# A change to a kernel

A Trainium2 kernel in raw Bass for eight cores. Each change is traced through the code before it is run; then its result is given, and at the end why.

## The inputs

From the reference program:

~~~python
kernel_name = 'mk_prb_d1_jaxref_1024_361a39'
def setup_inputs(seed: int = 0):
    np.random.seed(seed)
    _w = jnp.asarray
    def _L0_attn_setup():
        import jax, jax.numpy as jnp
        import numpy as np
        D_MODEL = 1024
        D_STATE = 128
        BATCH = 8
        SEQ = 4096
        key = jax.random.key(seed)
        ks = jax.random.split(key, 10)
        s = 0.1
        return {'x': jax.random.normal(ks[0], (BATCH, SEQ, D_MODEL), dtype=jnp.float32), 'Wi': jax.random.normal(ks[1], (D_STATE, D_MODEL), dtype=jnp.float32) * 0.02, 'bi': jnp.zeros((D_STATE,), dtype=jnp.float32), 'Ws': jax.random.normal(ks[2], (D_STATE, D_MODEL), dtype=jnp.float32) * 0.02, 'bs': jnp.zeros((D_STATE,), dtype=jnp.float32), 'Wo': jax.random.normal(ks[3], (D_MODEL, D_STATE), dtype=jnp.float32) * 0.02, 'bo': jnp.zeros((D_MODEL,), dtype=jnp.float32), 'A': jax.random.normal(ks[4], (D_STATE, D_STATE), dtype=jnp.float32) * s, 'B': jax.random.normal(ks[5], (D_STATE, D_STATE), dtype=jnp.float32) * s, 'C': jax.random.normal(ks[6], (D_STATE, D_STATE), dtype=jnp.float32) * s}
    _L0_attn_in = _L0_attn_setup()
    def _L0_ffn_setup():
        import jax, jax.numpy as jnp
        import numpy as np
        B, S, H, E, I, K = (2, 2048, 1024, 8, 1024, 2)
        ALPHA, LIMIT = (1.702, 7.0)
        key = jax.random.key(seed)
        ks = jax.random.split(key, 5)
        sc = 0.02
        return {'hidden_states': jax.random.normal(ks[0], (B, S, H), jnp.float32), 'router_weight': jax.random.normal(ks[1], (H, E), jnp.float32) * sc, 'gate_up_proj': jax.random.normal(ks[2], (E, H, 2 * I), jnp.float32) * sc, 'gate_up_proj_bias': jnp.zeros((E, 2 * I), jnp.float32), 'down_proj': jax.random.normal(ks[3], (E, I, H), jnp.float32) * sc, 'down_proj_bias': jnp.zeros((E, H), jnp.float32)}
    _L0_ffn_in = _L0_ffn_setup()
    _d = {
        "L0_attn_x": _L0_attn_in["x"],
        "L0_attn_Wi": _L0_attn_in["Wi"],
        "L0_attn_bi": _L0_attn_in["bi"],
        "L0_attn_Ws": _L0_attn_in["Ws"],
        "L0_attn_bs": _L0_attn_in["bs"],
        "L0_attn_Wo": _L0_attn_in["Wo"],
        "L0_attn_bo": _L0_attn_in["bo"],
        "L0_attn_A": _L0_attn_in["A"],
        "L0_attn_B": _L0_attn_in["B"],
        "L0_attn_C": _L0_attn_in["C"],
        "L0_ffn_router_weight": _L0_ffn_in["router_weight"],
        "L0_ffn_gate_up_proj": _L0_ffn_in["gate_up_proj"],
        "L0_ffn_gate_up_proj_bias": _L0_ffn_in["gate_up_proj_bias"],
        "L0_ffn_down_proj": _L0_ffn_in["down_proj"],
        "L0_ffn_down_proj_bias": _L0_ffn_in["down_proj_bias"],
    }
    _x0 = _d["L0_attn_x"]
    _d["L0_attn_x"] = jax.random.normal(jax.random.fold_in(jax.random.key(seed), 1), (2, 8192, 1024), dtype=_x0.dtype)
    del _x0
    return _d
~~~

## The kernel

This version passes the check below. Parts that the changes do not touch are left out, as marked.

~~~python
import numpy as np
import concourse.bass as bass
import concourse.mybir as mybir
from contextlib import ExitStack
from concourse.bass_utils import run_bass_kernel_spmd
F32 = mybir.dt.float32
BF16 = mybir.dt.bfloat16
I32 = mybir.dt.int32
U32 = mybir.dt.uint32
AX = mybir.AxisListType.X
ALU = mybir.AluOpType
ACT = mybir.ActivationFunctionType
DM = 1024
NTOK = 2048
W = 128
LCH = 32
NCH = NTOK // LCH
WCH = 96
WOFF = W - WCH
NSTEP = WCH + LCH
TW = W + NTOK
NDC = DM // 128
NT = NTOK // 128
# ... lines 24 to 28 left out
NB = 39
GR = 3
NG = NB // GR
NR = 3
GUS = 2 * NI * NDC
GH = GUS // 2
# ... lines 35 to 44 stand in the diff
        self.engine = engine
        self.values = {}
    def inc(self, ins, sem):
        self.values[sem.name] = self.values.get(sem.name, 0) + 1
        ins.then_inc(sem, 1)
        return sem, self.values[sem.name]
    def after(self, mark):
        self.engine.wait_ge(mark[0], mark[1])
def build_nc():
    nc = bass.Bass("TRN2", target_bir_lowering=False)
    def din(name, shape):
        return nc.dram_tensor(name, shape, F32, kind="ExternalInput").ap()
    d_xm = din("xm", [NTOK, DM])
    d_xw = din("xw", [W, DM])
    d_dmask = din("dmask", [128, 1])
    d_eye = din("eye", [128, 128])
    d_AT = din("AT", [128, 128])
    d_BT = din("BT", [128, 128])
    d_CT = din("CT", [128, 128])
    d_WiT = din("WiT", [128, NDC, 128])
    d_WsT = din("WsT", [128, NDC, 128])
    d_WoT = din("WoT", [128, DM])
    d_Wr = din("Wr", [128, NDC, 8])
    d_bi = din("bi", [128, 1])
    d_bs = din("bs", [128, 1])
# ... lines 70 to 81 stand in the diff
    wgu_at = -(-nc.sbuf_base // 32) * 32
    wd_at = wgu_at + 2 * NR * GUS
    with ExitStack() as es:
        def sb(name, shape, dt):
            return es.enter_context(nc.sbuf_tensor(name, shape, dt))
        def ps(name, shape, dt):
            return es.enter_context(nc.psum_tensor(name, shape, dt))
        def sem(name):
            return es.enter_context(nc.semaphore(name))
        wgu = sb("wgu", [128, NR * GUS], BF16)
        wd = sb("wd", [128, NR * DNS], BF16)
        xg = sb("xg", [128, GR, DM], BF16)
        mix = sb("mix", [128, 13 * 512], BF16)
        actT = sb("actT", [128, GR, DM], BF16)
        zbuf = sb("zbuf", [128, 3, DM], BF16)
        SPb = sb("SPb", [128, 1 + TW], BF16)
        Dt = sb("Dt", [128, TW + LCH], BF16)
        G = sb("G", [128, NTOK], BF16)
# ... lines 100 to 104 left out
        sI16 = sb("sI16", [128, 128], BF16)
        sI32 = sb("sI32", [128, 128], F32)
        sWoT = sb("sWoT", [128, DM], BF16)
        sWr = sb("sWr", [128, NDC, 8], BF16)
        sbi = sb("sbi", [128, 1], F32)
        sbs = sb("sbs", [128, 1], F32)
        brow = sb("brow", [56, 2 * NI], BF16)
        sdm = sb("sdm", [128, 1], F32)
# ... lines 113 to 119 stand in the diff
        epst = sb("epst", [128, 1], F32)
        ohm = sb("ohm", [128, NT, 8], BF16)
# ... lines 122 to 128 stand in the diff
        lx0 = sb("lx0", [128, NG, NR], U32)
        lx1 = sb("lx1", [128, NG, NR], U32)
        lxd = sb("lxd", [128, NG, NR], U32)
        pgu = [ps("pg0", [128, 512], F32), ps("pu0", [128, 512], F32),
               ps("pg1", [128, 512], F32), ps("pu1", [128, 512], F32)]
        py = [ps("py0", [128, 512], F32), ps("py1", [128, 512], F32)]
        ptr = ps("ptr", [128, 1024], BF16)
        pch = ps("pch", [128, 512], F32)
# ... lines 137 to 141 left out
        tmpi = wd[:, 2 * DNS + TW:3 * DNS].bitcast(I32)
        def tm(lo, shape, of=tmp):
            n = 1
            for k in shape:
                n *= k
            names = "abc"[:len(shape)]
            flat = of[:, lo:lo + n]
            if len(shape) == 1:
                return flat
            return flat.rearrange("p (%s) -> p %s" % (" ".join(names), " ".join(names)),
                                  **{x: k for x, k in zip(names, shape)})
        r8 = [tm(128 * i, [NT, 8]) for i in range(3)]
        oh = tm(384, [2, NT, 8])
        smask = tm(640, [8, NT])
        m12 = tm(768, [4, NT])
        wk = tm(832, [2, NT])
        slot = tm(864, [2, NT])
        slotp = tm(896, [2, NT])
        sloti = tm(928, [2, NT], tmpi)
# ... lines 161 to 166 stand in the diff
        gexp = tm(2144, [NG, 9])
        gev = tm(2272, [NG, 9])
        lis = tm(2400, [NG, NR])
        bsrc = tm(2144, [136])
        brest = tm(2304, [136])
# ... lines 172 to 174 left out
        xT = mix[:, 3584:3584 + GR * DM].rearrange("p (i f) -> p i f", f=DM)
        ohp = mix[:, 0:4096].rearrange("p (k t f) -> p k t f", k=2, f=128)
        eqb = mix[:, 4096:4096 + 32 * NB].rearrange("p (i b) -> p i b", b=NB)
        rmap = wgu[:, GUS:GUS + 32 * NB * 4].rearrange("p (i b v) -> p i b v", b=NB, v=4)
        sWiT = actT[:, 0].rearrange("p (d f) -> p d f", f=128)
        sWsT = actT[:, 1].rearrange("p (d f) -> p d f", f=128)
        sdbo = brow[0:11, 0:DM]
        sgub = brow[32:56, :]
        ys_bf = SPb[:, 0:NTOK]
        w11 = Dt[0:11, 0:NTOK]
        pxt = [ptr[:], py[1][:].bitcast(BF16)]
        plog = pgu[3][:, 0:128].rearrange("p (t e) -> p t e", e=8)
        prank = py[0][:, 0:128].rearrange("p (t e) -> p t e", e=8)
        ptot = py[0][:, 128:256].rearrange("p (t e) -> p t e", e=8)
        pmap = pgu[2][:, 0:NB * 4].rearrange("p (b v) -> p b v", v=4)
        def XN(t):
            return xg[:, 0] if t == NT else wgu[:, t * DM:(t + 1) * DM]
        def XR(t):
            at = (t // 4) * GUS + (t % 4) * 2 * DM if t < 12 else GH + (t - 12) * 2 * DM
            return wgu[:, at:at + 2 * DM].bitcast(F32)
# ... lines 195 to 200 stand in the diff
        s_wr = sem("s_wr")
        s_proj = sem("s_proj")
        s_const = sem("s_const")
        s_late = sem("s_late")
        s_x = [sem("s_x%d" % i) for i in range(NT + 1)]
# ... lines 206 to 216 left out
        s_z = [sem("s_z%d" % i) for i in range(3)]
        s_zr = [sem("s_zr%d" % i) for i in range(8)]
        s_y = sem("s_y")
# ... lines 220 to 225 left out
        s_map = sem("s_map")
        s_gu = sem("s_gu")
        s_ta = sem("s_ta")
        s_dn = sem("s_dn")
        s_tx = sem("s_tx")
# ... lines 231 to 236 stand in the diff
        s_u = sem("s_u")
        s_sp = sem("s_sp")
        s_sigw = sem("s_sigw")
        s_ae = sem("s_ae")
        s_sig = sem("s_sig")
        s_yev = sem("s_yev")
        s_step = sem("s_step")
        s_w11 = sem("s_w11")
        s_ys = sem("s_ys")
        s_v = sem("s_v")
# ... lines 247 to 254 left out
        s_idx = sem("s_idx")
        s_tab = sem("s_tab")
        s_lx = sem("s_lx")
        s_wtm = sem("s_wtm")
        s_gate = sem("s_gate")
        s_up = sem("s_up")
        s_tw = sem("s_tw")
# ... lines 262 to 267 stand in the diff
        XND = 16 * NT // 2
# ... lines 269 to 275 stand in the diff
            for dst, src in [(sWiT, d_WiT), (sWsT, d_WsT), (sbi[:], d_bi), (sbs[:], d_bs)]:
                g.dma_start(dst, src).then_inc(s_proj, 16)
            for dst, src in [(sAT[:], d_AT), (sBT[:], d_BT), (sCT[:], d_CT), (sdm[:], d_dmask),
                             (stri[:], d_tri), (rc[:], d_rc), (sI32[:], d_eye)]:
                g.dma_start(dst, src).then_inc(s_const, 16)
            g.wait_ge(s_x[NT], 16)
            g.dma_start(wd[:, 0:DNS], d_Wd[0:128, :]).then_inc(s_wd, 16)
            g.dma_start(sWoT[:], d_WoT).then_inc(s_late, 16)
            g.dma_start(brow[0:8, 0:DM], d_dbr).then_inc(s_late, 16)
            g.wait_ge(s_xnd[0], XND)
            g.wait_ge(s_xt, NT // 2)
            g.dma_start(wgu[:, 0:GH], d_W0[0:128, :]).then_inc(s_w0, 16)
            g.wait_ge(s_xnd[1], XND)
            g.wait_ge(s_xt, NT)
# ... lines 290 to 296 stand in the diff
                g.indirect_dma_start(out=xg[:, j % GR], out_offset=None, in_=d_xn,
                                     in_offset=bass.IndirectOffsetOnAxis(ap=gidx[:, j:j + 1], axis=0),
                                     bounds_check=last_token, oob_is_err=True).then_inc(s_xg[j % GR], 16)
            def load(dst, src, index, k, arrived):
                for place in range(1 if k == 0 else 0, NR):
                    g.indirect_dma_start(out=dst(place), out_offset=None, in_=src,
                                         in_offset=bass.IndirectOffsetOnAxis(ap=index[:, k, place:place + 1], axis=0),
                                         bounds_check=last_weight, oob_is_err=False).then_inc(arrived, 16)
            def load0(k):
# ... lines 306 to 308 left out
                else:
                    g.wait_ge(s_gu, 6 * k - 3)
                load(lambda p: wgu[:, p * GUS:p * GUS + GH], d_W0, lx0, k, s_l0)
            def load1(k):
                if k > 0:
                    g.wait_ge(s_gu, 6 * k)
# ... lines 315 to 321 left out
                load(lambda p: wd[:, p * DNS:(p + 1) * DNS], d_Wd, lxd, k, s_ld)
            gather(0)
            load0(0)
            gather(1)
# ... lines 326 to 347 stand in the diff
            for t in range(NT):
                s.dma_start(X(t), d_xm[t * 128:(t + 1) * 128, :]).then_inc(s_x[t], 16)
            s.dma_start(X(NT), d_xw[:, :]).then_inc(s_x[NT], 16)
            s.wait_ge(s_split, 3)
            for k in range(3):
                s.dma_start(d_gub[k], bpart[:, k, 0:128]).then_inc(s_bout, 16)
                s.dma_start(d_bo[k], bpart[:, k, 128:136]).then_inc(s_bout, 16)
# ... lines 355 to 377 stand in the diff
            def load_offset(name, table, top):
                reg = t.alloc_register(name)
                t.reg_load(reg, table)
                return reg, t.snap(reg, donate=True, min_val=0, max_val=2 * top,
                                   guaranteed_mod_val=0, out_of_modulus=1024)
            def ring_matmul(out, lhs, tile, at, value, o, start, stop):
                rhs = tile[:, bass.ds((value + 2 * o) // 2, 512)]
                ins = t.matmul(out, lhs, rhs, start=start, stop=stop, skip_group_check=True)
                t.free_register(lowered.lower(rhs.offset * 2 + at))
                return ins
            def x_transposes(tc):
# ... lines 389 to 393 left out
                for dc in range(NDC):
                    ins = t.transpose(pxt[tc % 2][:, dc * 128:(dc + 1) * 128],
                                      XN(tc)[:, dc * 128:(dc + 1) * 128], sI16[:])
                ins.then_inc(s_xt, 1)
            def logits(tc):
# ... lines 399 to 401 left out
                for dc in range(NDC):
                    ins = t.matmul(plog[:, tc, :], xfm[:, tc % 8, dc, :], sWr[:, dc, :],
                                   start=(dc == 0), stop=(dc == NDC - 1), skip_group_check=True)
                ins.then_inc(s_log, 1)
            def u_and_sp(q):
# ... lines 407 to 414 left out
                for dc in range(NDC):
                    ins = t.matmul(pgu[0][:, 0:n], sWiT[:, dc, :], xfm[:, c0:c0 + nt, dc, :],
                                   start=(dc == 0), stop=(dc == NDC - 1))
# ... lines 418 to 420 left out
                for dc in range(NDC):
                    ins = t.matmul(pgu[1][:, 0:n], sWsT[:, dc, :], xfm[:, c0:c0 + nt, dc, :],
                                   start=(dc == 0), stop=(dc == NDC - 1))
                ins.then_inc(s_ms, 1)
            def D_rows(q):
                n = 512 if q < 4 else 128
                c0 = W + 512 * q if q < 4 else 0
                bank = pgu[2 - 2 * (q % 2)]
# ... lines 429 to 433 left out
                elif q >= 2:
                    t.wait_ge(s_D, q - 1)
                t.matmul(bank[:, 0:n], sAT[:], SPb[:, c0:c0 + n],
                         start=True, stop=False, skip_group_check=True)
                t.matmul(bank[:, 0:n], sBT[:], u_bf[:, c0:c0 + n],
                         start=False, stop=True, skip_group_check=True).then_inc(s_md, 1)
# ... lines 440 to 449 left out
            def chain(n):
                if n == 0:
                    t.wait_ge(s_D, 5)
                else:
                    t.wait_ge(s_step, n)
                if n % 8 == 0:
                    b0 = WOFF + n
                    inj = Dt[:, b0:b0 + NTOK].rearrange("p (c l) -> p l c", l=LCH)[:, 0:8, :]
                    t.matmul(pch[:].rearrange("p (l c) -> p l c", c=NCH), sI16[:], inj,
                             start=True, stop=False, skip_group_check=True)
                if n == 0:
                    rhs = gz[:]
                elif n <= WCH:
                    rhs = gw[:, ((n - 1) % 2) * NCH:((n - 1) % 2) * NCH + NCH]
                else:
                    rhs = G[:, n - 1 - WCH:NTOK:LCH]
                t.matmul(pch[:, (n % 8) * NCH:(n % 8 + 1) * NCH], sAT[:], rhs,
                         start=False, stop=True, skip_group_check=True).then_inc(s_mstep, 1)
            for n in range(PRE[0]):
                chain(n)
            t.wait_ge(s_cnt, 1)
            t.matmul(py[0][:, 128:256], ones[:], ohm[:].rearrange("p t e -> p (t e)"),
                     start=True, stop=True, skip_group_check=True)
            t.matmul(py[0][:, 0:128], stri[:, 0], ohm[:].rearrange("p t e -> p (t e)"),
                     start=True, stop=True, skip_group_check=True).then_inc(s_rank, 1)
            for n in range(PRE[0], PRE[0] + PRE[1]):
                chain(n)
            for i in range(2 * NT):
                if i % NT == 0:
                    t.wait_ge(s_ohp, 2 + 2 * (i // NT))
                ins = t.matmul(pgu[2][:, 0:NB * 4], ohp[:, i // NT, i % NT, :],
# ... lines 481 to 483 left out
            def bank_free(k, turn):
                if turn > 0 and TURNS[turn - 1] >= 6 and k == NG - 1:
# ... lines 486 to 488 left out
                elif TURNS[turn - 1] < 6:
# ... lines 490 to 492 left out
            def x_group(k, i):
# ... lines 494 to 496 left out
                elif i == 0:
# ... lines 498 to 500 left out
                for q in range(NDC):
                    ins = t.transpose(ptr[:, q * 128:(q + 1) * 128], xg[:, i, q * 128:(q + 1) * 128], sI16[:])
                ins.then_inc(s_tx, 1)
            def act_group(k, u):
                bank_free(k, TURNS.index(u))
                t.wait_ge(s_act, 6 * k + u + 1)
                for q in range(4):
# ... lines 508 to 519 stand in the diff
                    else:
# ... lines 521 to 528 stand in the diff
                    else:
                        t.wait_ge(s_w11, q)
# ... lines 531 to 554 stand in the diff
                h, i = divmod(u, GR)
                j = GR * k + i
                n = 6 * k + u
                if i == 0:
# ... lines 559 to 567 left out
                pg, pu = pgu[2 * (n % 2)], pgu[2 * (n % 2) + 1]
                oe = ohe[32:56, j:j + 1].to_broadcast([24, 128])
                t.matmul(pg[:], oe, sgub[:, h * 512:(h + 1) * 512],
                         start=True, stop=False, skip_group_check=True)
                t.matmul(pu[:], oe, sgub[:, NI + h * 512:NI + (h + 1) * 512],
                         start=True, stop=False, skip_group_check=True)
                for dc in range(NDC):
                    o = h * GH + dc * 1024
                    lhs = xT[:, i, dc * 128:(dc + 1) * 128]
                    ring_matmul(pg[:], lhs, wgu, wgu_at, at, o, False, dc == NDC - 1)
                    ins = ring_matmul(pu[:], lhs, wgu, wgu_at, at, o + 512, False, dc == NDC - 1)
# ... lines 579 to 587 stand in the diff
                unit = 6 + i
                if i == 0:
                    if k == 0:
                        t.wait_ge(s_wd, 16)
                    t.wait_ge(s_ld, 16 * (2 + NR * k))
                reg, at = load_offset("dn%d" % j, rgt[0:1, 1, j:j + 1], (NR - 1) * DNS)
                for n in range(2):
                    if j > 0:
                        t.wait_ge(s_yev, 2 * j - 1 + n)
                    for ic in range(NDC):
                        if n == 0 and ic % 4 == 0:
                            t.wait_ge(s_ae, 6 * k + i + 1 + 3 * (ic // 4))
                        ins = ring_matmul(py[n][:], actT[:, i, ic * 128:(ic + 1) * 128], wd, wd_at, at,
# ... lines 601 to 608 stand in the diff
                        x_group(k + 1, i)
                t.free_register(reg)
            for n in range(PRE[0] + PRE[1], NPRE):
                chain(n)
            t.wait_ge(s_tab, 3)
            t.wait_ge(s_bias, 32)
            for i in range(GR):
                x_group(0, i)
            for k in range(NG):
                for u in range(6):
# ... lines 619 to 624 stand in the diff
        def _(v):
            c = Count(v)
            v.memset(gz[:], 0.0).then_inc(s_init, 1)
            v.memset(epst[:], EPS).then_inc(s_init, 1)
# ... lines 629 to 636 left out
            def moments(tc):
                b = tc % 2
                v.wait_ge(s_x[tc], 16)
# ... lines 640 to 645 left out
            def normalize(tc):
# ... lines 647 to 650 left out
                c.inc(v.tensor_scalar(XN(tc), X(tc), mv[:, b, 0:1], sd[:, b, 1:2],
                                      ALU.subtract, ALU.mult), s_xn)
# ... lines 653 to 669 left out
            down8 = rc[:, 78:86].unsqueeze(1).to_broadcast([128, NT, 8])
            def bc8(a):
                return a.unsqueeze(2).to_broadcast([128, NT, 8])
            def one_hot(k, src, best):
                m = c.inc(v.reduce_max(m12[:, best], src, AX), s_v)
                c.after(m)
                m = c.inc(v.tensor_tensor(r8[1], src, bc8(m12[:, best]), ALU.is_equal), s_v)
# ... lines 677 to 681 left out
                return c.inc(v.tensor_tensor(oh[:, k], r8[2], bc8(m12[:, 2]), ALU.is_equal), s_v)
# ... lines 683 to 686 left out
            m = c.inc(v.scalar_tensor_tensor(r8[0], oh[:, 0], -1e30, plog, ALU.mult, ALU.add), s_v)
# ... lines 688 to 699 left out
            m = c.inc(v.tensor_tensor_scan(r8[0].rearrange("p t e -> p (t e)"),
                                           smask.rearrange("p e t -> p (e t)"),
                                           r8[1].rearrange("p t e -> p (t e)"), 0.0, ALU.mult, ALU.add), s_v)
            c.after(m)
            m = c.inc(v.tensor_tensor(cmpk, cum[:, :, NT - 1:NT].to_broadcast([128, 8, 15]),
                                      rc[:, 94:109].unsqueeze(1).to_broadcast([128, 8, 15]), ALU.is_gt), s_v)
# ... lines 706 to 709 left out
            m = c.inc(v.tensor_scalar(ex8[:, 1, 0:8], ex8[:, 0, 0:8], 1.0, None, ALU.add), s_v)
            c.after(m)
            m = c.inc(v.tensor_tensor_scan(ex8[:, 3, 0:8], rc[:, 86:94], ex8[:, 1, 0:8], 0.0,
                                           ALU.mult, ALU.add), s_v)
# ... lines 714 to 717 left out
            m = c.inc(v.scalar_tensor_tensor(r8[1], first.unsqueeze(1).to_broadcast([128, NT, 8]), 128.0,
                                             r8[2], ALU.mult, ALU.add), s_v)
# ... lines 720 to 722 left out
            m = c.inc(v.tensor_mul(r8[1], r8[0], oh[:, 0]), s_v)
            m2 = c.inc(v.tensor_mul(r8[2], r8[0], oh[:, 1]), s_v)
            c.after(m)
            c.inc(v.reduce_sum(slot[:, 0], r8[1], AX), s_v)
# ... lines 727 to 745 stand in the diff
            mw = c.inc(v.tensor_sub(vals[:, :, :, 3], wk, vals[:, :, :, 2]), s_v)
            c.after(m)
            slot32 = slot.rearrange("p k t -> p (k t)")
            m = c.inc(v.tensor_tensor(eqb, rc[:, 39:78].unsqueeze(1).to_broadcast([128, 32, NB]),
                                      slot32.unsqueeze(2).to_broadcast([128, 32, NB]), ALU.is_equal), s_v)
            c.after(m)
            c.after(mw)
            for k in range(2):
                c.inc(v.tensor_tensor(ohp[:, k], stri[:, 1].unsqueeze(1).to_broadcast([128, NT, 128]),
                                      slotp[:, k].unsqueeze(2).to_broadcast([128, NT, 128]),
                                      ALU.is_equal), s_ohp)
                sl = slice(k * NT, (k + 1) * NT)
                c.inc(v.tensor_mul(rmap[:, sl], eqb[:, sl].unsqueeze(3).to_broadcast([128, NT, NB, 4]),
                                   vals[:, k].unsqueeze(2).to_broadcast([128, NT, NB, 4])), s_ohp)
            iob = rc[:, 0:39]
            m = c.inc(v.tensor_tensor(ge[:, :, 0:8], iob.unsqueeze(2).to_broadcast([128, NB, 8]),
                                      first.unsqueeze(1).to_broadcast([128, NB, 8]), ALU.is_ge), s_v)
            c.after(m)
            m = c.inc(v.reduce_sum(fj[:, 0], ge[:, :, 0:8], AX), s_v)
            c.after(m)
            c.inc(v.tensor_scalar(ohe[32:56], fj[32:56, 0], rc[32:56, 160:161], None, ALU.is_equal), s_tab)
            def ring(dst, lo):
                m = c.inc(v.tensor_mul(li24, ge[:, :, 0:8],
                                       rc[:, lo:lo + 8].unsqueeze(1).to_broadcast([128, NB, 8])), s_v)
                c.after(m)
                m = c.inc(v.reduce_sum(fj[:, 1 + dst], li24, AX), s_v)
                c.after(m)
                return c.inc(v.tensor_copy(rgt[:, dst], fj[:, 1 + dst]), s_tab)
            m = ring(0, 109)
            c.after(m)
            ring(1, 117)
# ... lines 777 to 787 stand in the diff
            c.after(m2)
            c.inc(v.tensor_add(wtm[:, :, 0:8], r8[0], r8[1]), s_wtm)
            grp = ex8[:, 0, 0:8]
            old = ex8[:, 3, 0:8]
            many = tm(1664, [8, 13])
            m = c.inc(v.tensor_tensor(many, first.unsqueeze(2).to_broadcast([128, 8, 13]),
                                      rc[:, 135:148].unsqueeze(1).to_broadcast([128, 8, 13]), ALU.is_ge), s_v)
# ... lines 795 to 797 left out
            m = c.inc(v.tensor_tensor(many, ex8[:, 2, 0:8].unsqueeze(2).to_broadcast([128, 8, 13]),
                                      rc[:, 134:147].unsqueeze(1).to_broadcast([128, 8, 13]), ALU.is_gt), s_v)
# ... lines 800 to 802 left out
            def load_index(dst, due):
                m = c.inc(v.tensor_tensor(ex8[:, 1, 0:8], due, old, ALU.max), s_v)
                c.after(m)
                m = c.inc(v.tensor_tensor(gexp, rc[:, 0:NG].unsqueeze(2).to_broadcast([128, NG, 9]),
                                          ex8[:, 1, 0:9].unsqueeze(1).to_broadcast([128, NG, 9]),
                                          ALU.is_equal), s_v)
                c.after(m)
                m = c.inc(v.tensor_mul(gev, gexp, rc[:, 125:134].unsqueeze(1).to_broadcast([128, NG, 9])), s_v)
# ... lines 811 to 813 left out
                return c.inc(v.tensor_scalar(dst, lis, BIG, None, ALU.add), s_lx)
            m = load_index(lxd[:], grp)
            c.after(m)
            m = c.inc(v.tensor_tensor(grp, grp, rc[:, 148:156], ALU.subtract), s_v)
# ... lines 818 to 821 left out
            def xt_out(k, i):
                v.wait_ge(s_tx, GR * k + i + 1)
                c.inc(v.tensor_copy(xT[:, i], ptr[:]), s_xT)
            for i in range(GR):
                xt_out(0, i)
            def elementwise(n):
                gt, sg, ut = el_g[n % 2], el_s[n % 2], el_u[n % 3]
                v.wait_ge(s_gu, n + 1)
                if n >= 2:
                    v.wait_ge(s_act, n - 1)
                c.inc(v.tensor_scalar(gt, pgu[2 * (n % 2)][:], LIMIT, None, ALU.min), s_gate)
                if n >= 3:
                    v.wait_ge(s_ta, n - 2)
                mu = c.inc(v.tensor_scalar(ut, pgu[2 * (n % 2) + 1][:], LIMIT, -LIMIT, ALU.min, ALU.max), s_up)
                v.wait_ge(s_sig, n + 1)
                m = c.inc(v.tensor_mul(sg, gt, sg), s_tw)
# ... lines 838 to 845 stand in the diff
                        c.inc(v.tensor_add(G[:, sl], G[:, sl], SPb[:, 1 + W + q * 512:1 + W + (q + 1) * 512]),
# ... lines 847 to 861 stand in the diff
            c = Count(a)
            def std(tc):
                b = tc % 2
                a.wait_ge(s_var, tc + 1)
# ... lines 866 to 879 left out
            def u_and_sp(q):
# ... lines 881 to 883 left out
                c.inc(a.activation(u_bf[:, c0:c0 + n], pgu[0][:, 0:n], ACT.Identity, bias=sbi[:]), s_u)
                a.wait_ge(s_ms, q + 1)
                c.inc(a.activation(SPb[:, 1 + c0:1 + c0 + n], pgu[1][:, 0:n], ACT.Identity, bias=sbs[:]), s_sp)
# ... lines 887 to 896 left out
            for q in range(5):
                n = 512 if q < 4 else 128
                c0 = W + 512 * q if q < 4 else 0
                bank = pgu[2 - 2 * (q % 2)]
                a.wait_ge(s_md, q + 1)
                if q < 4:
                    c.inc(a.copy(Dt[:, c0:c0 + n], bank[:, 0:n]), s_D)
                else:
                    c.inc(a.activation(Dt[:, 0:n], bank[:, 0:n], ACT.Copy, scale=sdm[:, 0:1]), s_D)
            def chain(n):
                a.wait_ge(s_mstep, n + 1)
                if n < WCH:
                    dst = gw[:, (n % 2) * NCH:(n % 2) * NCH + NCH]
                else:
                    dst = G[:, n - WCH:NTOK:LCH]
                c.inc(a.activation(dst, pch[:, (n % 8) * NCH:(n % 8 + 1) * NCH], ACT.Tanh), s_step)
            for n in range(PRE[0]):
                chain(n)
            a.wait_ge(s_dw, 1)
# ... lines 916 to 931 stand in the diff
                i, h = u % GR, u // GR
                a.wait_ge(s_ta, 6 * k + u + 1)
                c.inc(a.copy(actT[:, i, h * 512:(h + 1) * 512], ptr[:, 0:512]), s_ae)
            def sigmoid(n):
                a.wait_ge(s_gate, n + 1)
                c.inc(a.activation(el_s[n % 2], el_g[n % 2], ACT.Sigmoid, scale=ALPHA), s_sig)
# ... lines 938 to 944 stand in the diff
                                   scale=wsl[:, b:b + 1]), s_yev)
            for k in range(NG):
                for u in range(6):
                    if u == 0 and k > 0:
# ... lines 949 to 970 stand in the diff
    rc[:, 78:86] = 8 - np.arange(8)
    rc[:, 86:94] = 1
    rc[:, 94:109] = 128 * np.arange(1, 16)
    g = np.array([e % NR for e in range(NEXP)]) * GUS * 2
    d = np.array([e % NR for e in range(NEXP)]) * DNS * 2
    rc[:, 109:117] = np.diff(g, prepend=0)
    rc[:, 117:125] = np.diff(d, prepend=0)
    for m in range(1, NEXP):
        rc[:, 125 + m] = m * 128 + p - BIG
    rc[:, 134:148] = GR * np.arange(14)
# ... lines 981 to 987 stand in the diff
                L0_ffn_router_weight, L0_ffn_gate_up_proj, L0_ffn_gate_up_proj_bias,
                L0_ffn_down_proj, L0_ffn_down_proj_bias):
    f = lambda a: np.ascontiguousarray(np.asarray(a), dtype=np.float32)
    x = f(L0_attn_x).reshape(16384, DM)
# ... lines 992 to 998 left out
    com["eye"] = np.eye(128, dtype=np.float32)
    com["AT"] = np.ascontiguousarray(A.T)
    com["BT"] = np.ascontiguousarray(B.T)
    com["CT"] = np.ascontiguousarray(C.T)
    com["WiT"] = np.ascontiguousarray(Wi.T.reshape(NDC, 128, 128).transpose(1, 0, 2))
    com["WsT"] = np.ascontiguousarray(Ws.T.reshape(NDC, 128, 128).transpose(1, 0, 2))
    com["WoT"] = np.ascontiguousarray(Wo.T)
    com["Wr"] = np.ascontiguousarray(Wr.reshape(NDC, 128, 8).transpose(1, 0, 2))
# ... lines 1007 to 1009 left out
    for h in range(2):
        com["W%d" % h] = np.ascontiguousarray(gu[:, :, :, :, h]).reshape(NEXP * 128, GUS // 2)
    com["Wd"] = np.ascontiguousarray(dwn.reshape(NEXP, NDC, 128, DM).transpose(0, 2, 1, 3)).reshape(NEXP * 128, DNS)
    gb = np.concatenate([gub[:, 0::2], gub[:, 1::2]], axis=1)
    com["bias"] = np.concatenate([gb.reshape(128, 128), bo.reshape(128, 8)], axis=1)
    com["dbr"] = np.ascontiguousarray(dwb)
    tri = np.zeros((128, 2, 128), np.float32)
    tri[:, 0] = np.triu(np.ones((128, 128), np.float32), 1)
    tri[:, 1] = np.arange(128)
    com["tri"] = tri
    com["consts"] = constants()
    in_maps = []
    for c in range(8):
        m = dict(com)
        r0 = c * NTOK
        m["xm"] = np.ascontiguousarray(x[r0:r0 + NTOK])
        if c % 4 == 0:
            m["xw"] = np.zeros((W, DM), np.float32)
            m["dmask"] = np.zeros((128, 1), np.float32)
        else:
            m["xw"] = np.ascontiguousarray(x[r0 - W:r0])
            m["dmask"] = np.ones((128, 1), np.float32)
# ... lines 1032 to 1034 left out
def kernel(**inputs):
# ... lines 1036 to 1039 left out
    out = np.concatenate([np.asarray(res.results[c]["y"]) for c in range(8)], axis=0)
    return out.reshape(2, 8192, DM)
~~~

## The check

Each version is built for the chip and then run in the instruction-level simulator with its race detector on. The run must end, and the outputs must be finite and agree with the reference within bounds. A version can fail by a data race, a semaphore race, a deadlock, NaN or inf, wrong values, a read of memory that it has not written, or a refusal by the build. The simulator fills memory that was never written with NaN and refuses most reads of bytes that still belong to an earlier tile.

## Change 1, to the kernel above

~~~diff
--- before.py
+++ after.py
@@ -35,10 +35,9 @@
 DNS = NI * NDC
 BIG = 4096.0
 UNITS = 9
+YS_G = 6
 PRE = (6, 12, 6)
 NPRE = sum(PRE)
-YS_S = UNITS * (NG - 1) + 1
-W11_S = YS_S + 4
 TURNS = (0, 1, 2, 3, 4, 6, 5, 7, 8)
 class Count:
     def __init__(self, engine):
@@ -70,12 +69,12 @@
     d_bias = din("bias", [128, 136])
     d_dbr = din("dbr", [NEXP, DM])
     d_tri = din("tri", [128, 2, 128])
-    d_rc = din("consts", [128, 192])
+    d_rc = din("consts", [128, 200])
     d_W0 = din("W0", [NEXP * 128, GUS // 2])
     d_W1 = din("W1", [NEXP * 128, GUS // 2])
     d_Wd = din("Wd", [NEXP * 128, DNS])
     d_y = nc.dram_tensor("y", [NTOK, DM], F32, kind="ExternalOutput").ap()
-    d_z = nc.dram_tensor("z", [NB * 128, DM], BF16, kind="Internal").ap()
+    d_z = nc.dram_tensor("z", [2 * NTOK + 128, DM], BF16, kind="Internal").ap()
     d_xn = nc.dram_tensor("xn", [NTOK, DM], BF16, kind="Internal").ap()
     d_gub = nc.dram_tensor("gub", [3, 128, 128], BF16, kind="Internal").ap()
     d_bo = nc.dram_tensor("bo3", [3, 128, 8], BF16, kind="Internal").ap()
@@ -113,7 +112,7 @@
         bpart = sb("bpart", [128, 3, 136], BF16)
         stri = sb("stri", [128, 2, 128], BF16)
         ones = sb("ones", [128, 128], BF16)
-        rc = sb("rc", [128, 192], F32)
+        rc = sb("rc", [128, 200], F32)
         bn = sb("bn", [128, 2, 2, 6], F32)
         mv = sb("mv", [128, 2, 2], F32)
         sd = sb("sd", [128, 2, 2], F32)
@@ -122,7 +121,7 @@
         wtm = sb("wtm", [128, NT, 11], F32)
         vals = sb("vals", [128, 2, NT, 4], BF16)
         gidx = sb("gidx", [128, NB], U32)
-        zidx = sb("zidx", [128, 2, NT], U32)
+        sidx = sb("sidx", [128, NB], U32)
         wsl = sb("wsl", [128, NB], F32)
         rgt = sb("rgt", [128, 2, NB], U32)
         ohe = sb("ohe", [56, NB], BF16)
@@ -161,6 +160,7 @@
         ex8 = tm(960, [4, 16])
         cmpk = tm(1024, [8, 15])
         fj = tm(1152, [4, NB])
+        fji = tm(1152, [4, NB], tmpi)
         ge = tm(1312, [NB, 9])
         li24 = tm(1664, [NB, 8])
         pm_sb = tm(1984, [NB, 4])
@@ -195,6 +195,8 @@
         def ZR(t, k):
             at = (1 + t % 8 // 4) * GUS + GH + (t % 4 * 2 + k) * DM
             return wgu[:, at:at + DM]
+        def att_bank(n):
+            return pch if n < 10 or n % 5 == 0 else pgu[(n - 11) % 5]
         def X(t):
             return xwt if t == NT else xln[:, t * DM:(t + 1) * DM]
         s_eye = sem("s_eye")
@@ -231,6 +233,7 @@
         s_mstep = sem("s_mstep")
         s_mw = sem("s_mw")
         s_mys = sem("s_mys")
+        s_mat = sem("s_mat")
         s_cmb = sem("s_cmb")
         s_std = sem("s_std")
         s_xfm = sem("s_xfm")
@@ -262,6 +265,7 @@
         s_act = sem("s_act")
         s_xT = sem("s_xT")
         s_state = sem("s_state")
+        s_xa = sem("s_xa")
         s_out = sem("s_out")
         block = es.enter_context(nc.Block())
         N_CONST = 7
@@ -269,7 +273,7 @@
         @block.gpsimd
         def _(g):
             last_token = g.to_reg(NTOK - 1)
-            last_slot = g.to_reg(NB * 128 - 1)
+            last_row = g.to_reg(2 * NTOK + 127)
             last_weight = g.to_reg(NEXP * 128 - 1)
             g.dma_start(sI16[:], d_eye).then_inc(s_eye, 16)
             g.dma_start(sWr[:], d_Wr).then_inc(s_wr, 16)
@@ -290,7 +294,7 @@
             g.dma_start(wgu[:, GH:GUS], d_W1[0:128, :]).then_inc(s_w1, 16)
             def gather(j):
                 if j == 0:
-                    g.wait_ge(s_idx, 2)
+                    g.wait_ge(s_idx, 1)
                     g.wait_ge(s_xt, NT + 1)
                 if j >= GR:
                     g.wait_ge(s_tx, j - GR + 1)
@@ -326,22 +330,27 @@
             gather(2)
             load1(0)
             loadd(0)
+            def scatter(b):
+                if b == 0:
+                    g.wait_ge(s_idx, 3)
+                g.wait_ge(s_yev, 2 * (b + 1))
+                g.indirect_dma_start(out=d_z, out_offset=bass.IndirectOffsetOnAxis(ap=sidx[:, b:b + 1], axis=0),
+                                     in_=zbuf[:, b % 3], in_offset=None, bounds_check=last_row,
+                                     oob_is_err=True).then_inc(s_z[b % 3], 16)
             for k in range(1, NG):
                 for i in range(GR):
                     gather(GR * k + i)
+                if k > 1:
+                    scatter(GR * (k - 1) - 1)
                 load0(k)
                 load1(k)
+                scatter(GR * (k - 1))
+                scatter(GR * (k - 1) + 1)
                 loadd(k)
-            g.wait_ge(s_gu, 6 * NG)
+            for b in range(NB - GR - 1, NB):
+                scatter(b)
             for i in range(3):
                 g.wait_ge(s_z[i], 16 * NG)
-            for i in range(NT):
-                if i >= 8:
-                    g.wait_ge(s_cmb, 2 * (i - 7))
-                for k in range(2):
-                    g.indirect_dma_start(out=ZR(i, k), out_offset=None, in_=d_z,
-                                         in_offset=bass.IndirectOffsetOnAxis(ap=zidx[:, k, i:i + 1], axis=0),
-                                         bounds_check=last_slot, oob_is_err=True).then_inc(s_zr[i % 8], 16)
         @block.sync
         def _(s):
             s.dma_start(bsrc, d_bias).then_inc(s_bsrc, 16)
@@ -355,23 +364,19 @@
             s.wait_ge(s_bout, 96)
             s.dma_start(sgub, d_gub.rearrange("k (e c) f -> (k e) (c f)", e=8)).then_inc(s_bias, 16)
             s.dma_start(brow[8:11, 0:DM], d_bo.rearrange("k p f -> k (p f)")).then_inc(s_bias, 16)
-            def z_out(b):
-                s.wait_ge(s_yev, 2 * (b + 1))
-                s.dma_start(d_z[b * 128:(b + 1) * 128, :], zbuf[:, b % 3]).then_inc(s_z[b % 3], 16)
-            for b in range(NB - GR):
-                z_out(b)
             for i in range(NT):
                 if i == 0:
                     s.wait_ge(s_gu, 6 * NG - 3)
                 if i == 12:
                     s.wait_ge(s_gu, 6 * NG)
                 s.dma_start(XR(i), d_xm[i * 128:(i + 1) * 128, :]).then_inc(s_x[i], 16)
-            for b in range(NB - GR, NB):
-                z_out(b)
+            for i in range(3):
+                s.wait_ge(s_z[i], 16 * NG)
             for i in range(NT):
-                s.wait_ge(s_out, 2 * (i + 1))
-                s.dma_start(d_y[i * 128:(i + 1) * 128, :], XR(i)).then_inc(s_y, 16)
-            s.wait_ge(s_y, 16 * NT)
+                if i >= 8:
+                    s.wait_ge(s_cmb, 2 * (i - 7))
+                for k in range(2):
+                    s.dma_start(ZR(i, k), d_z[k * NTOK + i * 128:k * NTOK + (i + 1) * 128, :]).then_inc(s_zr[i % 8], 16)
         @block.tensor
         def _(t):
             lowered = t.get_value_cache()
@@ -508,12 +513,12 @@
                     ins = t.transpose(ptr[:, q * 128:(q + 1) * 128],
                                       el_u[u % 3][:, q * 128:(q + 1) * 128], sI16[:])
                 ins.then_inc(s_ta, 1)
-            def background(k, unit):
-                n = UNITS * k + unit
-                if NPRE + n < NSTEP:
-                    chain(NPRE + n)
-                elif YS_S <= n < W11_S:
-                    q = n - YS_S
+            def background(k, unit, b):
+                n = NPRE + 2 * (UNITS * k + unit) + b
+                if n < NSTEP:
+                    chain(n)
+                elif k == YS_G and b == 0 and 1 <= unit < 5:
+                    q = unit - 1
                     if q == 0:
                         t.wait_ge(s_step, NSTEP)
                         t.wait_ge(s_state, 4)
@@ -521,8 +526,8 @@
                         t.wait_ge(s_ys, q)
                     t.matmul(pch[:], sCT[:], G[:, q * 512:(q + 1) * 512],
                              start=True, stop=True).then_inc(s_mys, 1)
-                elif W11_S <= n:
-                    q = n - W11_S
+                elif k == YS_G and b == 0 and unit >= 5:
+                    q = unit - 5
                     if q == 0:
                         t.wait_ge(s_ys, 4)
                         t.wait_ge(s_wtm, 1)
@@ -531,24 +536,36 @@
                     for i in range(4):
                         ins = t.transpose(pch[0:11, i * 128:(i + 1) * 128], wtm[:, q * 4 + i, :], sI32[:])
                     ins.then_inc(s_mw, 1)
-            def combine(n):
+                elif k == NG - 1 and unit >= 4:
+                    attention(2 * (unit - 4) + b)
+            def attention(n):
                 i, h = divmod(n, 2)
                 cols = slice(h * 512, (h + 1) * 512)
                 if n == 0:
                     t.wait_ge(s_w11, 4)
-                    t.wait_ge(s_ys, 4)
                     t.wait_ge(s_late, 32)
+                elif n <= 10:
+                    t.wait_ge(s_xa, n)
+                elif n < 15:
                     t.wait_ge(s_up, 6 * NG)
-                if n >= 4:
-                    t.wait_ge(s_out, n - 3)
-                bank = pgu[n % 4]
+                else:
+                    t.wait_ge(s_xa, n - 4)
+                bank = att_bank(n)
                 t.matmul(bank[:], ys_bf[:, i * 128:(i + 1) * 128], sWoT[:, cols],
                          start=True, stop=False, skip_group_check=True)
                 t.matmul(bank[:], w11[:, i * 128:(i + 1) * 128], sdbo[:, cols],
-                         start=False, stop=False, skip_group_check=True)
+                         start=False, stop=True, skip_group_check=True).then_inc(s_mat, 1)
+            def combine(n):
+                i, h = divmod(n, 2)
+                cols = slice(h * 512, (h + 1) * 512)
+                if n < 4:
+                    t.wait_ge(s_xa, 2 * NT)
+                else:
+                    t.wait_ge(s_out, n - 3)
                 if h == 0:
                     t.wait_ge(s_zr[i % 8], 32 * (i // 8 + 1))
-                t.matmul(bank[:], sI16[:], ZR(i, 0)[:, cols], start=False, stop=False, skip_group_check=True)
+                bank = pgu[n % 4]
+                t.matmul(bank[:], sI16[:], ZR(i, 0)[:, cols], start=True, stop=False, skip_group_check=True)
                 t.matmul(bank[:], sI16[:], ZR(i, 1)[:, cols],
                          start=False, stop=True, skip_group_check=True).then_inc(s_cmb, 1)
             def gate_up(k, u):
@@ -579,9 +596,11 @@
                     if dc == NDC - 1:
                         ins.then_inc(s_gu, 1)
                     if dc == 2:
-                        background(k, u)
+                        background(k, u, 0)
                     if dc == 3 and u >= 2:
                         act_group(k, u - 2)
+                    if dc == 5:
+                        background(k, u, 1)
                 t.free_register(reg)
             def down(k, i):
                 j = GR * k + i
@@ -601,8 +620,8 @@
                                           ic * 1024 + n * 512, ic == 0, ic == NDC - 1)
                         if ic == NDC - 1:
                             ins.then_inc(s_dn, 1)
-                        if ic == 3 and n == 0:
-                            background(k, unit)
+                        if ic == 3:
+                            background(k, unit, n)
                     if n == 0 and i < 2:
                         act_group(k, 4 + i)
                     elif n == (i < 2) and k + 1 < NG:
@@ -619,6 +638,8 @@
                     gate_up(k, u)
                 for i in range(GR):
                     down(k, i)
+            for n in range(10, 2 * NT):
+                attention(n)
             for n in range(2 * NT):
                 combine(n)
         @block.vector
@@ -727,19 +748,17 @@
             c.after(m2)
             m = c.inc(v.reduce_sum(slot[:, 1], r8[2], AX), s_v)
             c.after(m)
-            mz = c.inc(v.tensor_copy(zidx[:], slot), s_idx)
             m = c.inc(v.tensor_copy(sloti, slot), s_v)
             c.after(m)
             m = c.inc(v.tensor_scalar(sloti, sloti, 127, None, ALU.bitwise_and), s_v)
             c.after(m)
             m = c.inc(v.tensor_copy(slotp, sloti), s_v)
             c.after(m)
-            c.after(mz)
             m = c.inc(v.tensor_sub(slot, slot, slotp), s_v)
             v.wait_ge(s_sigw, 1)
             mw = c.inc(v.tensor_scalar(wk[:, 1], wk[:, 0], -1.0, 1.0, ALU.mult, ALU.add), s_v)
             c.inc(v.tensor_copy(vals[:, :, :, 0], rc[:, 158:159].unsqueeze(2).to_broadcast([128, 2, NT])), s_v)
-            c.inc(v.tensor_copy(vals[:, :, :, 1], rc[:, 161:177].unsqueeze(1).to_broadcast([128, 2, NT])), s_v)
+            c.inc(v.tensor_copy(vals[:, :, :, 1], rc[:, 161:193].rearrange("p (k t) -> p k t", k=2)), s_v)
             c.after(mw)
             mw = c.inc(v.tensor_copy(vals[:, :, :, 2], wk), s_v)
             c.after(mw)
@@ -777,11 +796,17 @@
             v.wait_ge(s_map, 1)
             m = c.inc(v.tensor_copy(pm_sb, pmap), s_v)
             c.after(m)
-            m = c.inc(v.scalar_tensor_tensor(fj[:, 0], pm_sb[:, :, 1], 128.0, pm_sb[:, :, 0],
+            m = c.inc(v.scalar_tensor_tensor(fj[:, 3], pm_sb[:, :, 1], 128.0, pm_sb[:, :, 0],
                                              ALU.mult, ALU.add), s_v)
             c.after(m)
-            c.inc(v.tensor_scalar(gidx[:], fj[:, 0], -1.0, 0.0, ALU.add, ALU.max), s_idx)
+            m = c.inc(v.tensor_scalar(fji[:, 2], fj[:, 3], -1.0, None, ALU.add), s_v)
+            c.after(m)
+            c.inc(v.tensor_scalar(gidx[:].bitcast(I32), fji[:, 2], NTOK - 1, None, ALU.bitwise_and), s_idx)
             c.inc(v.tensor_add(wsl[:], pm_sb[:, :, 2], pm_sb[:, :, 3]), s_idx)
+            m = c.inc(v.tensor_scalar(fj[:, 1], fj[:, 3], 0.0, rc[:, 159:160], ALU.is_equal, ALU.mult), s_v)
+            c.after(m)
+            m = c.inc(v.scalar_tensor_tensor(sidx[:], fj[:, 3], -1.0, fj[:, 1], ALU.add, ALU.add), s_idx)
+            c.after(m)
             c.after(m_wtm)
             m = c.inc(v.tensor_mul(r8[0], oh[:, 0], bc8(wk[:, 0])), s_v)
             m2 = c.inc(v.tensor_mul(r8[1], oh[:, 1], bc8(wk[:, 1])), s_v)
@@ -838,8 +863,15 @@
                 c.after(mu)
                 c.after(m)
                 c.inc(v.scalar_tensor_tensor(ut, ut, 1.0, sg, ALU.add, ALU.mult), s_act)
+            def attention(n):
+                i, h = divmod(n, 2)
+                cols = slice(h * 512, (h + 1) * 512)
+                v.wait_ge(s_mat, n + 1)
+                if h == 0:
+                    v.wait_ge(s_x[i], 32)
+                c.inc(v.tensor_add(XR(i)[:, cols], att_bank(n)[:], XR(i)[:, cols]), s_xa)
             for k in range(NG):
-                if k == NG - 1:
+                if k == YS_G:
                     v.wait_ge(s_step, NSTEP)
                     for q in range(4):
                         sl = slice(q * 512, (q + 1) * 512)
@@ -847,15 +879,19 @@
                               s_state)
                 for u in range(6):
                     elementwise(6 * k + u)
+                    if k == NG - 1 and u >= 4:
+                        attention(2 * (u - 4))
+                        attention(2 * (u - 4) + 1)
                 if k + 1 < NG:
                     for i in range(GR):
                         xt_out(k + 1, i)
+            for n in range(4, 2 * NT):
+                attention(n)
             for n in range(2 * NT):
                 i, h = divmod(n, 2)
                 cols = slice(h * 512, (h + 1) * 512)
                 v.wait_ge(s_cmb, n + 1)
-                if h == 0:
-                    v.wait_ge(s_x[i], 32)
+                v.wait_ge(s_xa, n + 1)
                 c.inc(v.tensor_add(XR(i)[:, cols], pgu[n % 4][:], XR(i)[:, cols]), s_out)
         @block.scalar
         def _(a):
@@ -916,16 +952,16 @@
             c.inc(a.activation(wk[:, 0], m12[:, 3], ACT.Sigmoid), s_sigw)
             for n in range(PRE[0], NPRE):
                 chain(n)
-            def background(k, unit):
-                n = UNITS * k + unit
-                if NPRE + n < NSTEP:
-                    chain(NPRE + n)
-                elif YS_S <= n < W11_S:
-                    q = n - YS_S
+            def background(k, unit, b):
+                n = NPRE + 2 * (UNITS * k + unit) + b
+                if n < NSTEP:
+                    chain(n)
+                elif k == YS_G and b == 0 and 1 <= unit < 5:
+                    q = unit - 1
                     a.wait_ge(s_mys, q + 1)
                     c.inc(a.copy(ys_bf[:, q * 512:(q + 1) * 512], pch[:]), s_ys)
-                elif W11_S <= n:
-                    q = n - W11_S
+                elif k == YS_G and b == 0 and unit >= 5:
+                    q = unit - 5
                     a.wait_ge(s_mw, q + 1)
                     c.inc(a.copy(w11[:, q * 512:(q + 1) * 512], pch[0:11, :]), s_w11)
             def act_out(k, u):
@@ -938,7 +974,7 @@
             def y_out(b, h):
                 a.wait_ge(s_dn, 2 * b + h + 1)
                 if b == 0:
-                    a.wait_ge(s_idx, 3)
+                    a.wait_ge(s_idx, 2)
                 if b >= 3 and h == 0:
                     a.wait_ge(s_z[b % 3], 16 * (b // 3))
                 c.inc(a.activation(zbuf[:, b % 3, h * 512:(h + 1) * 512], py[h][:], ACT.Copy,
@@ -949,22 +985,28 @@
                         y_out(GR * k - 1, 1)
                     if u > 0:
                         sigmoid(6 * k + u - 1)
-                    background(k, u)
+                    background(k, u, 0)
                     if u >= 2:
                         act_out(k, u - 2)
+                    background(k, u, 1)
                 for i in range(GR):
                     if i == 0:
                         sigmoid(6 * k + 5)
                     else:
                         y_out(GR * k + i - 1, 1)
-                    background(k, 6 + i)
+                    background(k, 6 + i, 0)
                     if i < 2:
                         act_out(k, 4 + i)
                     y_out(GR * k + i, 0)
+                    background(k, 6 + i, 1)
             y_out(NB - 1, 1)
+            for i in range(NT):
+                a.wait_ge(s_out, 2 * (i + 1))
+                a.dma_start(d_y[i * 128:(i + 1) * 128, :], XR(i)).then_inc(s_y, 16)
+            a.wait_ge(s_y, 16 * NT)
     return nc
 def constants():
-    rc = np.zeros((128, 192), np.float32)
+    rc = np.zeros((128, 200), np.float32)
     p = np.arange(128, dtype=np.float32)
     rc[:, 0:39] = np.arange(39)
     rc[:, 39:78] = 128 * np.arange(39)
@@ -981,7 +1023,8 @@
     rc[:, 150:156] = 1
     rc[:, 158] = p + 1
     rc[:, 160] = p % 8 + 1
-    rc[:, 161:177] = np.arange(16)
+    rc[:, 159] = 2 * NTOK + 1 + p
+    rc[:, 161:193] = np.arange(32)
     return rc
 def prep_inputs(L0_attn_x, L0_attn_Wi, L0_attn_bi, L0_attn_Ws, L0_attn_bs,
                 L0_attn_Wo, L0_attn_bo, L0_attn_A, L0_attn_B, L0_attn_C,
~~~

### Trace

1. The diff, hunk by hunk.
 - Constants: `YS_G = 6` replaces `YS_S`/`W11_S`. `consts` and `rc` grow to 200 columns.
 - `d_z` becomes 2*2048+128 = 4224 rows. `zidx` becomes `sidx`, and `fji` is an int32 view of the bytes of `fj`.
 - `att_bank`, `s_mat` and `s_xa` are new.
 - gpsimd: `gather` waits for `s_idx` 1. Indirect scatters of `zbuf` into `d_z` replace plain stores on sync, and the final gathers go away.
 - sync: it reads `d_z` straight into `ZR`, and the `d_y` stores move to the scalar queue.
 - tensor: `background` takes a third argument `b` and is called twice per unit. `attention` is split from `combine`.
 - vector: the index arithmetic changes, `attention(n)` adds into `XR`, and `combine` results are added afterwards.
 - scalar: two `background` calls per unit, `y_out` waits for `s_idx` 2, then the stores.

2. Slot map. `vals[...,1]` now holds 0..31 from `rc[:, 161:193]`, exact in BF16. Then `fj[:, 3]` = 128*v1 + v0 = row + 1, or 0 for an empty slot. `fji[:, 2]` is row − 1 + 1 − 1, that is the row, or −1 when empty. `bitwise_and` with 2047 gives the token, or 2047 for −1, which is inside `last_token`. For an empty slot `sidx` is 4097 + p − 1 = 4096 + p, at most 4223 = `last_row`. All bounds hold.

3. Can `fji[:, 2]` overwrite `fj[:, 2]` while `ring(1, 117)` still copies it to `rgt`? The write follows `c.after(m)` on later vector instructions (`pm_sb`, then `fj[:, 3]`), and the vector queue is strict FIFO. The copy precedes those marks. `sidx` is the third `s_idx` increment, and the `c.after(m)` after it holds the rest of the chain, so `scatter`'s wait for 3 fits. `gather` at 1 (`gidx`) and `y_out` at 2 (`wsl`) match as well.

4. Removed `c.after(mz)`: it protected `slot` from `tensor_sub` while `zidx` was copied. That copy is gone, and the `sloti` copy is waited for.

5. Scatter order against `zbuf`. Group k: `y_out(3k, 0)` waits for `scatter(3k-3)`, issued in segment k after `s_gu` 6k. `y_out(3k+2, 0)` waits for `scatter(3k-1)`, issued in segment k+1 after gathers that need `s_tx` up to 3k+3, which is `x_group(k, 2)` from group k−1. For k = 1 that means `s_tx` 6 and `scatter(2)`. At the end, 32, 33 and 34 come from k = 12 and 35..38 from the last loop. Each printed wait has an earlier producer; `loadd`'s own wait is in left-out lines.

6. Dump rows. Blocks beyond the used ones are wholly empty, so two neighbouring scatters could both write rows 4096..4223. `scatter(b)` is held behind the completion of b−3, through `y_out`, but not behind that of its neighbour b−1. The Trainium skill's DMA page says DMAs on one queue are not ordered in their writes. So 37 and 38 may overlap in DRAM without order, if the token counts leave both empty. Both write zeros. This stays an open hazard that depends on data, and it arises in the last group.

7. Chain at double rate. n = 24 + 2*(9k+unit) + b. First trip k = 0: steps 24, 25. Middle k = 3, unit 0: 78, 79. The last step, 127, falls at 9k+unit = 51, k = 5, unit 6, b = 1. Tensor order in a gate unit is dc 2 (b0), dc 3 (`act_group`), dc 5 (b1); scalar order is b0, `act_out`, b1. Step n waits for `s_step` n from scalar's previous step. In a down unit the tensor order is b0, `act_group`, b1, and scalar has b0, `act_out`, `y_out(.,0)`, b1, with `s_dn` already raised by n = 0. Both streams agree.

8. Group 6: vector waits for `s_step` 128 before its `G` additions, reached in group 5. Tensor's ys at units 1..4 waits for `s_state` 4, needing only earlier vector work. w11 runs at units 5..8, k = 6. `ys_bf` overlays `SPb`, whose vector reads precede `s_mys` through `s_state`. This section closes.

9. Group 12, tensor side. `elif k == NG - 1 and unit >= 4: attention(2 * (unit - 4) + b)`. In gate unit u = 4, `background(k, u, 0)` at dc 2 runs `attention(0)`: it waits for `s_w11` 4 and `s_late` 32, writes `pch`, increments `s_mat` to 1. At dc 5, `background(k, u, 1)` runs `attention(1)`, which takes `elif n <= 10: t.wait_ge(s_xa, n)`, a wait for `s_xa` 1. Who raises it?

10. Only vector's `attention(n)` increments `s_xa`, a semaphore new in this change. Vector's loop is `elementwise(6 * k + u)` and then, for k = 12 and u >= 4, `attention(2 * (u - 4))` and `attention(2 * (u - 4) + 1)`. For k = 12, u = 4 the call is `elementwise(76)`, whose first wait is `v.wait_ge(s_gu, n + 1)`, that is 77.

11. Where does `s_gu` reach 77? It rises once per gate unit, by `if dc == NDC - 1: ins.then_inc(s_gu, 1)`, NDC = 8, so at dc 7. Units 0..75 give 76; unit 76 itself gives the 77th. Its dc 7 matmul lies after the dc 5 call in the same tensor stream. Tensor therefore stands at dc 5 for `s_xa` 1, while vector stands before `attention(0)` for `s_gu` 77.

12. Can anything get past? The PSUM and TensorE pages let only LDWEIGHTS move ahead of running matmuls; MATMULs complete in program order, so the later matmul cannot pass the blocked one. No earlier branch of `background` catches k = 12: n is at least 24 + 2*112 = 248, and `YS_G` is 6. `XR(0)` needs `s_gu` 75, already met, so the load is not the blocker. The cycle does not depend on data or timing.

13. Remaining places. `att_bank` gives `pch` for n up to 10, then `pgu[0..3]` for 11..14, `pch` at 15; index 4 never occurs. n = 11..14 wait for `s_up` 78, and from 15 on `s_xa` n−4 covers the previous user, n−5. `combine` n < 4 waits for `s_xa` 32. `ZR` loads wait for every `s_z`, and `XR(12)` for `s_gu` 78.

14. Weighing: the mutual wait in steps 9 to 12 is certain on every schedule and sits at the fifth gate unit of the last group. The dump-row overlap is only possible and mostly concerns blocks whose results come after that point. The forecast is a hang: tensor on `s_xa` 1, vector on `s_gu` 77.

Verdict before the run: it deadlocks (chance of passing: 4 in 100).

### Result

The version deadlocked.

~~~text
DeadlockException: Deadlock detected!
simulate(): machine quiescent with 5 timeline(s) still parked — deadlock:
  Core 0: PE waits for DVE, DVE waits for PE.
  Core 0: PE is stuck at I-8143 (EventSemaphore, just before kernel.py:554): s_xa (Sem194) is 0 and must be >= 1. DVE I-9781 (TensorTensor, kernel.py:872) would add 1, but comes 12 instructions after I-9769, where DVE is stuck; 31 more instructions would add to it.
  Core 0: DVE is stuck at I-9769 (EventSemaphore, just before kernel.py:857): s_gu (Sem155) is 76 and must be >= 77. PE I-8157 (Matmult, kernel.py:390) would add 1, but comes 10 instructions after I-8143, where PE is stuck; 1 more instruction would add to it.
  Core 0: PL is stuck at I-379 (EventSemaphore, just before kernel.py:337): s_yev (Sem171) is 72 and must be >= 74. ACT I-10896 (Activation, kernel.py:980) would add 1, but comes 10 instructions after I-10886, where ACT is stuck; 5 more instructions would add to it.
  Core 0: SP is stuck at I-431 (EventSemaphore, just before kernel.py:372): s_gu (Sem155) is 76 and must be >= 78. PE I-8157 (Matmult, kernel.py:390) would add 1, but comes 10 instructions after I-8143, where PE is stuck; 1 more instruction would add to it.
  Core 0: ACT is stuck at I-10886 (EventSemaphore, just before kernel.py:973): s_gate (Sem188) is 76 and must be >= 77. DVE I-9771 (TensorScalarPtr, kernel.py:857) would add 1, but comes 2 instructions after I-9769, where DVE is stuck; 1 more instruction would add to it.
~~~

## Trying a fix

Trace steps 9 to 11: PE is parked on `s_xa` 1 before unit 76 raises `s_gu` to 77, and DVE is parked on `s_gu` 77 before `attention(0)`. The same slip stands at unit 77 with `attention(3)` and `attention(2)`. Step 6's dump-row overlap is closed too.

~~~diff
--- before.py
+++ after.py
@@ -335,4 +335,6 @@
                     g.wait_ge(s_idx, 3)
                 g.wait_ge(s_yev, 2 * (b + 1))
+                if b > 0:
+                    g.wait_ge(s_z[(b - 1) % 3], 16 * ((b - 1) // 3 + 1))
                 g.indirect_dma_start(out=d_z, out_offset=bass.IndirectOffsetOnAxis(ap=sidx[:, b:b + 1], axis=0),
                                      in_=zbuf[:, b % 3], in_offset=None, bounds_check=last_row,
@@ -879,7 +881,8 @@
                               s_state)
                 for u in range(6):
+                    if k == NG - 1 and u >= 4:
+                        attention(2 * (u - 4))
                     elementwise(6 * k + u)
                     if k == NG - 1 and u >= 4:
-                        attention(2 * (u - 4))
                         attention(2 * (u - 4) + 1)
                 if k + 1 < NG:
~~~

DVE now runs `attention(0)` after `elementwise(75)` and `attention(2)` after `attention(1)`, needing only `s_mat` 1 and 3 from the dc 2 calls, so PE passes both dc 5 waits and raises `s_gu` to 77 and 78. The new `s_z` wait names a scatter already issued on the same queue, so it closes no cycle. The remaining risk is the tail, never run so far: the other attention units, the `ZR` loads and the stores may hide a second fault. Chance of passing: 82 in 100.

The patched version passed the check.

The run confirms that the deadlock is gone and that the check finds no fault in the patched version, both edits together; that version was not run on a chip. The forecast's "needing only `s_mat` 1 and 3" is short: both calls also wait for `s_x[i]` 32. The reorder cures the deadlock. The `s_z` wait, tested by no run alone, also holds later Pool work until the scatter before has landed. Separate dump rows per `b % 3` would be another way to keep neighbouring scatters off the same rows, since `y_out` already orders `scatter(b)` after `scatter(b - 3)`; that was not run.

## Why change 1 failed

The rule comes from the code: two in-order queues block for good when every instruction that could raise either wait stands later in the other blocked queue. Before the change no such pair existed here, because `combine` followed all the gate units and first waited for `s_up` 6 * NG. A chip would hang too: the TensorE page says MATMULs start and complete in program order and only LDWEIGHTS is pulled ahead, so the dc 7 increment cannot precede the blocked matmul.

The trace in hindsight. The forecast was right. Steps 9 to 11 decided it.

Step 2 is false: "row − 1 + 1 − 1, that is the row". `fj[:, 3]` is row + 1, so `fji[:, 2]` is row + 1 − 1 = row. Its "the token" and "4223 = `last_row`" hold.

Step 6's doubt about unordered writes to the dump rows is not settled by this result. The patched version does not have it: each scatter after the first waits for the `s_z` count of the one before. Whether the overlap would have been reported is not run. Step 6's "it arises in the last group" is too narrow: the 4096 token slots can fill as few as 32 of the 39 blocks, and the empty slots of a partly filled block go to dump rows too, so the overlap can begin before group 12. Step 5 rested partly on left-out lines of `loadd`.

To carry over. When work with a handshake between two engines is put in the middle of a unit, check that the partner's reply does not stand behind a wait for an increment that the first engine raises only after the point where it waits for the reply. Here that was the unit's final increment.
